# A change to a kernel

A Trainium2 kernel in raw Bass. Each change is traced through the code before it is run; then its result is given, and at the end why.

## The inputs

The reference program's inputs, by name, type and shape:

~~~text
x: float32 [3125, 256]
src: int32 [53125]
dst: int32 [53125]
edge_type_16: int32 [53125]
edge_weight1: float32 [53125, 1]
L0_gnn_W1: float32 [256, 256]
L0_gnn_b1: float32 [256]
L0_gnn_W2: float32 [256, 256]
L0_gnn_b2: float32 [256]
L0_gnn_W3: float32 [256, 256]
L0_gnn_b3: float32 [256]
L0_ffn_Wr: float32 [256, 8]
L0_ffn_br: float32 [8]
L0_ffn_W1: float32 [8, 256, 256]
L0_ffn_b1: float32 [8, 256]
L0_ffn_g1: float32 [8, 256]
L0_ffn_be1: float32 [8, 256]
L0_ffn_m1: float32 [8, 256]
L0_ffn_v1: float32 [8, 256]
L0_ffn_W2: float32 [8, 256, 256]
L0_ffn_b2: float32 [8, 256]
L0_ffn_g2: float32 [8, 256]
L0_ffn_be2: float32 [8, 256]
L0_ffn_m2: float32 [8, 256]
L0_ffn_v2: float32 [8, 256]
L0_ffn_Wo: float32 [8, 256, 256]
L0_ffn_bo: float32 [8, 256]
L1_gnn_weight: float32 [16, 256, 256]
L1_gnn_gate_weight: float32 [16, 256, 1]
L1_ffn_Wr: float32 [256, 8]
L1_ffn_br: float32 [8]
L1_ffn_W1: float32 [8, 256, 512]
L1_ffn_b1: float32 [8, 512]
L1_ffn_W2: float32 [8, 512, 256]
L1_ffn_b2: float32 [8, 256]
L1_ffn_gamma: float32 [256]
L1_ffn_beta: float32 [256]
~~~

## The kernel

This version passes the check below. Parts that the changes do not touch are left out, as marked.

~~~python
from contextlib import ExitStack
import concourse.bass as bass
from concourse import mybir
from concourse.alu_op_type import AluOpType as ALU
F32 = mybir.dt.float32
BF16 = mybir.dt.bfloat16
I32 = mybir.dt.int32
ACT = mybir.ActivationFunctionType
AX_X = mybir.AxisListType.X
P = 128
N_NODES = 3125
N_EDGES = 53125
D = 256
HALVES = D // P
TILES = -(-N_NODES // P)
ROWS = TILES * P
TAIL = N_NODES - (TILES - 1) * P
CHUNK = 5
CHUNKS = TILES // CHUNK
UNITS = -(-CHUNK // 2)
CROWS = CHUNK * P
NH = CROWS // 2
GE = 8
GROUP = GE * P
GROUPS = -(-N_EDGES // GROUP)
GTAIL = N_EDGES - (GROUPS - 1) * GROUP
RING = 4
RELS = 16
E0 = 8
F1 = 512
FT = F1 // P
TOP_K = 2
LN_EPS = 1e-5
BN_EPS = 1e-3
PROLOGUE = 12
FOLLOW = [12, 12, 12, 4, 0]
AGGS = 4
BIG = 4096.0
CAPACITY = float(-(-(N_NODES * 5) // (4 * E0)))
class Steps:
    def __init__(self, eng, sem, turn=0, per_turn=0):
        self.eng, self.sem, self.n, self.base, self.per_turn = eng, sem, 0, turn * per_turn, per_turn
    def done(self, ins):
        ins.then_inc(self.sem, 1)
        self.n += 1
        self.eng.wait_ge(self.sem, self.base + self.n)
    def end(self):
        assert self.n == self.per_turn, self.n
def mix_plan(follow):
    if follow == PROLOGUE:
        return 3, (0, 2, 3, 4, 5, 6, 7), 2
    return (3, (), follow - 3) if follow else (0, (), 0)
def streamed(c, n):
    real = N_NODES - (CHUNKS - 1) * CROWS if isinstance(c, int) and c == CHUNKS - 1 else CROWS
    return min(NH, real - n * NH)
def build(nc, a, out):
    with ExitStack() as ctx:
        _build(nc, a, out, ctx)
def _build(nc, a, out, ctx):
    def sb(name, shape, dt=F32):
        return ctx.enter_context(nc.sbuf_tensor(name, shape, dt))
    def sem(name):
        return ctx.enter_context(nc.semaphore(name))
    gcn_table = [nc.dram_tensor(f"gcn_table{l}", (ROWS, D), F32).ap() for l in range(3)]
    rel_table = nc.dram_tensor("rel_table", (N_NODES * RELS, D), F32).ap()
# ... lines 66 to 72 left out
    xs = sb("xs", [P, HALVES, CROWS])
    stage = union[:, 0:8192].rearrange("p (s r f) -> p s r f", s=2, r=RELS)
    hh = union[:, 0:5120].rearrange("p (s m n) -> p s m n", s=2, m=FT)
    lo1h = union[:, 0:1024].bitcast(BF16).rearrange("p (s w j) -> p s w j", s=2, j=GE)
    hi1h = union[:, 1024:1024 + GE * TILES].bitcast(BF16).rearrange("p (s w j) -> p s w j", s=2, j=GE)
    values = rows[:, 0:2, :].bitcast(BF16).rearrange("p u (w j) -> p (u w) j", j=GE)
    gspread = union[:, 1536:1792].rearrange("p (k q) -> p k q", k=2)
    edge_i = union[:, 2048:6144].bitcast(I32).rearrange("p (k e) -> p k e", k=4)
    edge_f = union[:, 6144:10240].rearrange("p (k e) -> p k e", k=4)
    gw = sb("gw", [P, 3, HALVES, D])
    gb = sb("gb", [P, 3, D])
    weights = sb("weights", [P, 3, E0 * HALVES * D])
    wa, wb, wc = (weights[:, i, :].rearrange("p (e k f) -> p e k f", e=E0, k=HALVES) for i in range(3))
    rw = weights[:, 0:2, :].rearrange("p k (r f) -> p k r f", r=RELS)
    rg = sb("rg", [P, HALVES, RELS])
    s1 = weights[:, 2, 0:2048].rearrange("p (s k f) -> p s k f", s=TOP_K, k=HALVES)
    s2 = weights[:, 2, 2048:4096].rearrange("p (s k f) -> p s k f", s=TOP_K, k=FT)
# ... lines 90 to 96 left out
    dstc = sb("dstc", [P, GROUPS, GE])
    wgtc = sb("wgtc", [P, GROUPS, GE])
    scratch = xn[:, :, :].rearrange("p t f -> p (t f)")
    tmpc = scratch[:, 0:4 * GROUPS * GE].rearrange("p (k g j) -> p k g j", k=4, j=GE)
# ... lines 101 to 105 left out
    rel_dst = sb("rel_dst", [P, GROUPS, GE])
    idx_src = sb("idx_src", [P, GROUPS + RING, GE], I32)
    idx_rel = sb("idx_rel", [P, GROUPS + RING, GE], I32)
    src_f = sb("src_f", [P, GROUPS, GE])
    idx_ring = sb("idx_ring", [P, AGGS, RING, GE], I32)
    base0 = sb("base0", [P, GROUPS])
    base_f = sb("base_f", [P, GROUPS])
# ... lines 113 to 124 left out
    br0 = sb("br0", [1, E0])
    rout = sb("rout", [P, CHUNK, E0])
    rtmp = sb("rtmp", [P, CHUNK])
    bnp = sb("bnp", [80, 2, P])
    bnc = sb("bnc", [P, 2, 5, 16])
    bn_s = sb("bn_s", [P, 2, 16])
    bn_t = sb("bn_t", [P, 2, 16])
    gates = sb("gates", [P, TILES, RELS])
    wr1 = sb("wr1", [P, HALVES, E0])
    small = sb("small", [1, 12, E0])
    iota8 = sb("iota8", [1, E0])
    sel_i = sb("sel_i", [1, 4], I32)
    mean_t = sb("mean_t", [P, HALVES])
    b1s = union[0:FT, 5120:5376].rearrange("p (s f) -> p s f", s=TOP_K)
    b1c = sb("b1c", [P, TOP_K, FT])
    b2s = union[0:1, 5376:5888].rearrange("p (s f) -> p s f", s=TOP_K)
    wsel = sb("wsel", [P, TOP_K])
    b2m = union[0:1, 5888:6400].rearrange("p (s f) -> p s f", s=2)
    b2_all = gb[:, 0, :]
    gam = sb("gam", [P, D])
    bet = sb("bet", [P, D])
    ps = ctx.enter_context(nc.psum_tensor("ps", [P, 8, 512], F32))
    ld_edges, ld_x, ld_gcn, ld_mix, ld_rel, ld_mix2 = (sem("ld_" + n) for n in ("edges", "x", "gcn", "mix", "rel", "mix2"))
    consts = sem("consts")
    once_steps, mix_steps, back_steps, out_steps = (
        sem(n) for n in ("once_steps", "mix_steps", "back_steps", "out_steps"))
    edges_f = sem("edges_f")
    edges_tr = sem("edges_tr")
    gstat_ready = sem("gstat_ready")
    gspread_mm = sem("gspread_mm")
    plan_ready = sem("plan_ready")
    deg_in, deg_sd, gcn_added, bo_added = sem("deg_in"), sem("deg_sd"), sem("gcn_added"), sem("bo_added")
    hist_1h, hist_mm, hist_done = sem("hist_1h"), sem("hist_mm"), sem("hist_done")
    ln_var = [sem(f"ln_var{i}") for i in range(5)]
    ln_sd = [sem(f"ln_sd{i}") for i in range(5)]
    ln_row = [sem(f"ln_row{i}") for i in range(4)]
    tr_mm = [sem(f"tr_mm{i}") for i in range(6)]
    tr_ev = [sem(f"tr_ev{i}") for i in range(6)]
    table_out = [sem(f"table_out{i}") for i in range(4)]
    idx_copied = [sem(f"idx_copied{i}") for i in range(AGGS)]
    gathered = [[sem(f"gathered{i}_{s}") for s in range(RING)] for i in range(AGGS)]
    onehot_ready = [sem(f"onehot_ready{i}") for i in range(AGGS)]
    group_mm = [sem(f"group_mm{i}") for i in range(AGGS)]
    agg_added = [sem(f"agg_added{i}") for i in range(AGGS)]
    pass_base = [sem(f"pass_base{i}") for i in range(AGGS)]
    groups_issued = sem("groups_issued")
    xs_copied, agg_done = sem("xs_copied"), sem("agg_done")
    y_mm, y_ev = sem("y_mm"), sem("y_ev")
    gelu_done, row_ready, rows_free = sem("gelu_done"), sem("row_ready"), sem("rows_free")
    rout_mm, rout_max, rout_exp, rout_ready = (sem("rout_" + n) for n in ("mm", "max", "exp", "ready"))
    ld_bo = sem("ld_bo")
    bn_tr, bn_var, bn_sd, bn_ready = (sem("bn_" + n) for n in ("tr", "var", "sd", "ready"))
    l1_mm, l1_ev, l2_mm, l2_ev, yo_mm, yo_ev = (sem(n) for n in ("l1_mm", "l1_ev", "l2_mm", "l2_ev", "yo_mm", "yo_ev"))
    xr_copied = sem("xr_copied")
    gate_mm, gate_ready = sem("gate_mm"), sem("gate_ready")
    rel_mm, rel_ev_a, rel_ev_v, rel_out = sem("rel_mm"), sem("rel_ev_a"), sem("rel_ev_v"), [sem("rel_out0"), sem("rel_out1")]
    back_mm, back_ev = sem("back_mm"), sem("back_ev")
    rows_copied, beta_added, fin_scaled = sem("rows_copied"), sem("beta_added"), sem("fin_scaled")
    mean_mm, mean_ev, log_mm, exp_in, exp_out = (sem(n) for n in ("mean_mm", "mean_ev", "log_mm", "exp_in", "exp_out"))
    sel_ready, sel_ld1, sel_ld2, sel_tr, sel_ev, wsel_in, wsel_mm = (
        sem(n) for n in ("sel_ready", "sel_ld1", "sel_ld2", "sel_tr", "sel_ev", "wsel_in", "wsel_mm"))
    b2_ready, b2_mm, b2_copied, b2_added, w2_scaled = (
        sem(n) for n in ("b2_ready", "b2_mm", "b2_copied", "b2_added", "w2_scaled"))
    hid_mm, hid_ev, fo_mm, fo_ev, fin_ready, out_done = (
        sem(n) for n in ("hid_mm", "hid_ev", "fo_mm", "fo_ev", "fin_ready", "out_done"))
    block = ctx.enter_context(nc.Block())
    @block.sync
    def _(sp):
        for k, name in enumerate(("dst", "src", "edge_type_16")):
            sp.wait_ge(consts, 4)
            sp.dma_start(edge_i[0:GROUPS - 1, k, :],
                         a[name][0:(GROUPS - 1) * GROUP].rearrange("(g e) -> g e", g=GROUPS - 1)).then_inc(ld_edges, 16)
            sp.dma_start(edge_i[GROUPS - 1:GROUPS, k, 0:GTAIL],
                         a[name][(GROUPS - 1) * GROUP:N_EDGES].rearrange("(g e) -> g e", g=1)).then_inc(ld_edges, 16)
        sp.dma_start(edge_f[0:GROUPS - 1, 3, :], a["edge_weight1"][0:(GROUPS - 1) * GROUP, :]
                     .rearrange("(g e) o -> g (e o)", g=GROUPS - 1)).then_inc(ld_edges, 16)
        sp.dma_start(edge_f[GROUPS - 1:GROUPS, 3, 0:GTAIL], a["edge_weight1"][(GROUPS - 1) * GROUP:N_EDGES, :]
                     .rearrange("(g e) o -> g (e o)", g=1)).then_inc(ld_edges, 16)
        sp.dma_start(x_res[:, 0:TILES - 1, :],
                     a["x"][0:(TILES - 1) * P, :].rearrange("(t p) f -> p t f", p=P)).then_inc(ld_x, 16)
        sp.dma_start(x_res[0:TAIL, TILES - 1, :], a["x"][(TILES - 1) * P:N_NODES, :]).then_inc(ld_x, 16)
        for l in range(3):
            sp.dma_start(gw[:, l, :, :], a[f"L0_gnn_W{l + 1}"].rearrange("(k p) f -> p k f", p=P)).then_inc(ld_gcn, 16)
            sp.dma_start(gb[:, l, :], a[f"L0_gnn_b{l + 1}"].partition_broadcast(P)).then_inc(ld_gcn, 16)
        for w, name in ((wa, "L0_ffn_W1"), (wb, "L0_ffn_W2"), (wc, "L0_ffn_Wo")):
            for e in range(E0):
                sp.dma_start(w[:, e, :, :], a[name][e].rearrange("(k p) f -> p k f", p=P)).then_inc(ld_mix, 16)
        for q, names in enumerate((("b1", "g1", "be1", "m1", "v1"), ("b2", "g2", "be2", "m2", "v2"))):
            for n, name in enumerate(names):
                sp.dma_start(bnp[n * 16:(n + 1) * 16, q, :],
                             a["L0_ffn_" + name].rearrange("e (h p) -> (e h) p", p=P)).then_inc(ld_mix, 16)
        sp.dma_start(wr0[:, :, :], a["L0_ffn_Wr"].rearrange("(k p) e -> p k e", p=P)).then_inc(ld_mix, 16)
        sp.dma_start(br0[:, :], a["L0_ffn_br"].rearrange("(o e) -> o e", o=1)).then_inc(ld_mix, 16)
        for k in range(HALVES):
            sp.dma_start(rg[:, k, :], a["L1_gnn_gate_weight"][:, k * P:(k + 1) * P, :].rearrange("r p o -> p (r o)"),
                         allow_slow_non_contiguous=True).then_inc(ld_rel, 16)
# ... lines 221 to 224 left out
        def chunk_out(table, c, src, done):
            sp.dma_start(table[bass.ds(c * CROWS, CROWS), :].rearrange("(u p) f -> p u f", p=P), src).then_inc(done, 16)
# ... lines 227 to 245 left out
        def rel_rows(k, s, real=P):
            sp.wait_ge(rel_ev_a, k * 4 + 8)
            sp.wait_ge(rel_ev_v, k * 4 + 8)
            sp.dma_start(rel_table[bass.ds(k * P * RELS, real * RELS), :].rearrange("(p r) f -> p r f", r=RELS),
                         stage[0:real, s, :, :]).then_inc(rel_out[s], 16)
        with sp.Fori(0, TILES // 2) as k2:
            rel_rows(k2 * 2, 0)
            rel_rows(k2 * 2 + 1, 1)
        rel_rows(TILES - 1, 0, TAIL)
        sp.wait_ge(sel_ready, 1)
        chosen = [sp.value_load(sel_i[0:1, s:s + 1], min_val=0, max_val=E0 - 1) for s in range(TOP_K)]
        for s, e in enumerate(chosen):
            sp.dma_start(s1[:, s, :, :], a["L1_ffn_W1"][bass.ds(e, 1), :, :]
                         .rearrange("o (k p) f -> p (o k) f", p=P)).then_inc(sel_ld1, 16)
            sp.dma_start(b1s[:, s, :], a["L1_ffn_b1"][bass.ds(e, 1), :]
                         .rearrange("o (k p) -> (o k) p", p=P)).then_inc(sel_ld1, 16)
        for s, e in enumerate(chosen):
            sp.dma_start(s2[:, s, :, :], a["L1_ffn_W2"][bass.ds(e, 1), :, :]
                         .rearrange("o (k p) f -> p (o k) f", p=P)).then_inc(sel_ld2, 16)
            sp.dma_start(b2s[:, s, :], a["L1_ffn_b2"][bass.ds(e, 1), :]).then_inc(sel_ld2, 16)
        with sp.Fori(0, TILES - 1) as k:
            sp.wait_ge(fin_ready, k + 1)
            sp.dma_start(out[bass.ds(k * P, P), :], x_res[:, k, :]).then_inc(out_done, 16)
        sp.wait_ge(fin_ready, TILES)
        sp.dma_start(out[(TILES - 1) * P:N_NODES, :], x_res[0:TAIL, TILES - 1, :]).then_inc(out_done, 16)
        sp.wait_ge(out_done, 16 * TILES)
    @block.gpsimd
    def _(g):
        g.memset(edge_i[:, 0, :], -1).then_inc(consts, 1)
        g.memset(edge_i[:, 1:4, :], 0).then_inc(consts, 1)
        g.memset(edge_f[:, 3, :], 0.0).then_inc(consts, 1)
        g.memset(x_res[:, TILES - 1, :], 0.0).then_inc(consts, 1)
        g.memset(xt[:, :, ROWS:], 0.0).then_inc(consts, 1)
        g.iota(iota_w[:, :], [[1, P]], base=0, channel_multiplier=0,
               allow_small_or_imprecise_dtypes=True).then_inc(consts, 1)
        g.iota(iota8[:, :], [[1, E0]], base=0, channel_multiplier=0,
               allow_small_or_imprecise_dtypes=True).then_inc(consts, 1)
        g.memset(ones[:, :], 1.0).then_inc(consts, 1)
        g.memset(zero_bf[:, :], 0.0).then_inc(consts, 1)
        g.wait_ge(consts, 8)
        g.affine_select(out=ident[:, :], in_=ones[:, :], compare_op=ALU.is_equal, fill=0.0,
                        base=0, pattern=[[-1, P]], channel_multiplier=1).then_inc(consts, 1)
        g.affine_select(out=row_mask[:, :], in_=ones[:, 0:TILES], compare_op=ALU.is_ge, fill=0.0,
                        base=N_NODES - 1, pattern=[[-P, TILES]], channel_multiplier=-1).then_inc(consts, 1)
        g.memset(zero_f[:, :], 0.0).then_inc(consts, 1)
        for l in range(AGGS):
            table = gcn_table[l] if l < 3 else rel_table
            if l == 0:
                g.wait_ge(plan_ready, 1)
                passes = g.value_load(npass[0:1, 0:1], min_val=1, max_val=26)
            if l == 3:
                g.wait_ge(tr_ev[4], CHUNK + TILES)
                for s in range(2):
                    g.tensor_copy(xr[:, s, :, :], xt[:, :, s * P:(s + 1) * P]).then_inc(xr_copied, 1)
                with g.Fori(1, TILES // 2) as k2:
                    for s in range(2):
                        k = k2 * 2 + s
                        g.wait_ge(rel_mm, (k - 1) * 8)
                        g.tensor_copy(xr[:, s, :, :], xt[:, :, bass.ds(k * P, P)]).then_inc(xr_copied, 1)
                g.wait_ge(rel_mm, (TILES - 2) * 8)
                g.tensor_copy(xr[:, 0, :, :], xt[:, :, ROWS - P:ROWS]).then_inc(xr_copied, 1)
                g.wait_ge(rel_out[0], 16 * (TILES // 2 + 1))
                g.wait_ge(rel_out[1], 16 * (TILES // 2))
            else:
                g.wait_ge(table_out[l], 16 * CHUNKS)
            if l > 0:
                g.wait_ge(agg_done, l)
            with g.Fori(0, passes) as m:
                with g.Fori(0, GROUPS // RING) as i:
                    for s in range(RING):
                        g.wait_ge(idx_copied[l], m * GROUPS + i * RING + s + 1)
                        g.sem_inc(groups_issued, 1)
                        for j in range(GE):
                            g.indirect_dma_start(
                                out=ring[:, s, j, :], out_offset=None, in_=table[:, :],
                                in_offset=bass.IndirectOffsetOnAxis(ap=idx_ring[:, l, s, j:j + 1], axis=0),
                            ).then_inc(gathered[l][s], 16)
        g.wait_ge(ld_mix2, 64)
        with g.Fori(0, CHUNKS) as c:
            for u in range(CHUNK):
                k = c * CHUNK + u
                g.wait_ge(ln_row[3], k + 1)
                g.tensor_tensor(x_res[:, k, :], x_res[:, k, :], bet[:, :], ALU.add).then_inc(beta_added, 1)
        g.wait_ge(b2_copied, 1)
        with g.Fori(0, CHUNKS) as c:
            for u in range(CHUNK):
                k = c * CHUNK + u
                g.wait_ge(rows_copied, k + 1)
                g.tensor_tensor(xn[:, k, :], xn[:, k, :], b2_all[:, :], ALU.add).then_inc(b2_added, 1)
    @block.tensor
    def _(pe):
        pe.wait_ge(consts, 12)
        for l in range(AGGS):
            pe.sem_inc(group_mm[l], 3)
        for k in range(4):
            pe.wait_ge(edges_f, min(k + 1, 3))
            if k == 3:
                pe.wait_ge(ld_edges, 16 * 8)
            for j in range(GE):
                mm = pe.transpose(ps[:, k, j * GROUPS:(j + 1) * GROUPS],
                                  edge_f[0:GROUPS, k, j * P:(j + 1) * P], ident[0:GROUPS, 0:GROUPS])
            mm.then_inc(edges_tr, 1)
        pe.wait_ge(gstat_ready, 1)
        pe.matmul(ps[:, 4, 0:GROUPS], gspread[0:GROUPS, 0, :], ident[0:GROUPS, 0:GROUPS], start=True, stop=True)
        pe.matmul(ps[:, 5, 0:GROUPS], gspread[0:GROUPS, 1, :], ident[0:GROUPS, 0:GROUPS],
                  start=True, stop=True).then_inc(gspread_mm, 1)
        deg = ps[:, 6, 0:TILES]
        pe.sem_inc(hist_mm, 2)
        pe.matmul(deg, zero_bf[:, :], zero_bf[:, 0:TILES], start=True, stop=False, skip_group_check=True)
        with pe.Fori(0, GROUPS // 2) as i:
            for s in range(2):
                pe.wait_ge(hist_1h, i * 2 + s + 1)
                for j in range(GE):
                    mm = pe.matmul(deg, lo1h[:, s, :, j], hi1h[:, s, :, j], start=False, stop=False,
                                   skip_group_check=True)
                mm.then_inc(hist_mm, 1)
        pe.matmul(deg, zero_bf[:, :], zero_bf[:, 0:TILES], start=False, stop=True,
                  skip_group_check=True).then_inc(hist_done, 1)
        def transposes(tile, ready, which, c, first=0):
            for u in range(CHUNK):
                k = c * CHUNK + u
                pe.wait_ge(ready, k + (first + 1))
                pe.wait_ge(tr_ev[which], k + 1)
                for h in range(HALVES):
                    mm = pe.transpose(ps[:, u, h * P:(h + 1) * P], tile(u)[:, h * P:(h + 1) * P], ident[:, :])
                mm.then_inc(tr_mm[which], 1)
        def chunk_row(u):
            return rows[:, u, :]
        pe.wait_ge(plan_ready, 1)
        for c in range(CHUNKS):
            transposes(lambda u: xn[:, c * CHUNK + u, :], ln_row[0], 0, c)
        pe.wait_ge(ld_mix, 16 * (3 * E0 + 12))
        for q in range(2):
            mm = pe.transpose(ps[:, 5, q * 80:(q + 1) * 80], bnp[:, q, :], ident[0:80, 0:80])
        mm.then_inc(bn_tr, 1)
        passes = pe.value_load(npass[0:1, 0:1], min_val=1, max_val=26)
        ordered = pe.value_load(npass[0:1, 1:2], min_val=0, max_val=1)
        pe.wait_ge(ld_gcn, 16 * 6)
        pe.wait_ge(bn_ready, 1)
        def group(l, t, turn, s):
            pe.wait_ge(gathered[l][s], (turn + 1) * (16 * GE))
            pe.wait_ge(onehot_ready[l], t + 1)
            pe.wait_ge(agg_added[l], t + 2)
            for h in range(HALVES):
                for j in range(GE):
                    mm = pe.matmul(ps[:, 7, h * P:(h + 1) * P], ring[:, s, j, h * P:(h + 1) * P],
                                   onehot[:, s % 2, j, :], start=(j == 0), stop=(j == GE - 1))
            mm.then_inc(group_mm[l], 1)
        def groups(l, t0, n):
            with pe.Fori(0, n // RING) as i:
                for s in range(RING):
                    group(l, t0 + i * RING + s, t0 // RING + i, s)
        def y_products(l, c):
            pe.wait_ge(xs_copied, l * CHUNKS + 1 + c)
            pe.wait_ge(tr_ev[l + 1 if l < 2 else 4], c * CHUNK + CHUNK)
            for u in range(CHUNK):
                if u % 2 == 0:
                    pe.wait_ge(y_ev, c * CHUNK + (l * TILES + min(u + 2, CHUNK)))
                for h in range(HALVES):
                    mm = pe.matmul(ps[:, 4 + u // 2, (u % 2) * D:(u % 2 + 1) * D], xs[:, h, u * P:(u + 1) * P],
                                   gw[:, l, h, :], start=(h == 0), stop=(h == 1))
                if u % 2 == 1 or u == CHUNK - 1:
                    mm.then_inc(y_mm, 1)
        def gcn_chunk(l, c, _):
            y_products(l, c)
            transposes(chunk_row, row_ready, l + 1, c, l * TILES)
        def experts_out(t, e):
            pe.wait_ge(l2_ev, t * 2 + 4)
            for u in range(CHUNK):
                if u % 2 == 0:
                    pe.wait_ge(yo_ev, t * CHUNK + min(u + 2, CHUNK))
                for h in range(HALVES):
                    mm = pe.matmul(ps[:, 4 + u // 2, (u % 2) * D:(u % 2 + 1) * D], h2[:, h, u * P:(u + 1) * P],
                                   wc[:, e, h, :], start=(h == 0), stop=(h == 1))
                if u % 2 == 1 or u == CHUNK - 1:
                    mm.then_inc(yo_mm, 1)
# ... lines 422 to 488 left out
        def stage_of(l, chunk):
            with pe.If_eq(pe.to_reg(ordered), 1):
                groups(l, 0, PROLOGUE)
                with pe.Fori(0, 3) as c:
                    t0, turn = c * PROLOGUE + PROLOGUE, (c + 1) * (PROLOGUE // RING)
                    chunk(l, c, (t0, turn, FOLLOW[0]))
                    if chunk is not mix_chunk:
                        done = RING if chunk is back_chunk else 0
                        with pe.Fori(0, (FOLLOW[0] - done) // RING) as i:
                            for s in range(RING):
                                group(l, t0 + done + i * RING + s, turn + done // RING + i, s)
                for c in (3, 4):
                    t0 = PROLOGUE * (c + 1) if c == 3 else GROUPS
                    chunk(l, c, (t0, t0 // RING, FOLLOW[c]))
                    if chunk is gcn_chunk:
# ... lines 504 to 517 left out
        for k in range(TILES):
            for h in range(HALVES):
                mm = pe.matmul(ps[:, 7, k * RELS:(k + 1) * RELS], xt[:, h, k * P:(k + 1) * P], rg[:, h, :],
                               start=(h == 0), stop=(h == 1))
        mm.then_inc(gate_mm, 1)
        pe.wait_ge(gate_ready, 1)
        def rel_products(k, s):
            pe.wait_ge(xr_copied, k + 1)
            for r in range(RELS // 2):
                pe.wait_ge(rel_ev_v if r % 2 else rel_ev_a, k * 4 + r // 2 + 1)
                for h in range(HALVES):
                    mm = pe.matmul(ps[:, (r % 2) * 4 + r // 2, :], xr[:, s, h, :],
                                   rw[:, h, 2 * r:2 * r + 2, :].rearrange("p r f -> p (r f)"),
                                   start=(h == 0), stop=(h == 1))
                mm.then_inc(rel_mm, 1)
# ... lines 533 to 556 left out
        def experts_chunk(c):
# ... lines 558 to 571 left out
            for u in range(CHUNK):
                if u % 2 == 0:
                    pe.wait_ge(fo_ev, c * CHUNK + min(u + 2, CHUNK))
                acc = ps[:, 4 + u // 2, (u % 2) * D:(u % 2 + 1) * D]
                for s in range(TOP_K):
# ... lines 577 to 583 left out
            experts_chunk(c)
        experts_chunk(CHUNKS - 1)
    @block.scalar
    def _(act):
        for i in range(6):
            act.sem_inc(tr_ev[i], CHUNK)
        act.sem_inc(l2_ev, 2)
        act.sem_inc(hid_ev, 2)
        act.sem_inc(rel_ev_a, 4)
        def evacuate(which, c, dst):
            for u in range(CHUNK):
                k = c * CHUNK + u
                act.wait_ge(tr_mm[which], k + 1)
                act.activation(dst(k, u), ps[:, u, 0:D].rearrange("p (h n) -> p h n", h=HALVES),
                               ACT.Copy).then_inc(tr_ev[which], 1)
        def into_xt(k, u):
            return xt[:, :, bass.ds(k * P, P)]
        def into_xs(k, u):
            return xs[:, :, u * P:(u + 1) * P]
        def ln_sqrt(i, c):
            act.wait_ge(ln_var[i], c + 1)
            act.activation(rstd[:, :], rstd[:, :], ACT.Sqrt).then_inc(ln_sd[i], 1)
        act.wait_ge(deg_in, 1)
        act.activation(dinv[:, :], dinv[:, :], ACT.Sqrt).then_inc(deg_sd, 1)
        act.wait_ge(ln_var[0], CHUNKS)
        act.activation(rstd0[:, :], rstd0[:, :], ACT.Sqrt).then_inc(ln_sd[0], 1)
        with act.Fori(0, CHUNKS) as c:
            evacuate(0, c, into_xt)
        act.wait_ge(bn_var, 1)
        act.activation(bn_s[:, :, :], bn_s[:, :, :], ACT.Sqrt).then_inc(bn_sd, 1)
        for l in range(2):
            with act.Fori(0, CHUNKS) as c:
                for u in range(CHUNK):
                    k = c * CHUNK + u
                    act.wait_ge(y_ev, k + (l * TILES + CHUNK + 1))
                    act.activation(rows[:, u, :], rows[:, u, :], ACT.Gelu_apprx_tanh).then_inc(gelu_done, 1)
                evacuate(l + 1, c, into_xt)
        with act.Fori(0, CHUNKS) as c:
            ln_sqrt(1, c)
            evacuate(3, c, into_xs)
            act.wait_ge(rout_max, c + 1)
            act.activation(rout[:, :, :], rout[:, :, :], ACT.Exp).then_inc(rout_exp, 1)
            for e in range(E0):
                t = c * E0 + e
                for layer, (mm, ev, h) in enumerate(((l1_mm, l1_ev, h1), (l2_mm, l2_ev, h2))):
# ... lines 629 to 636 left out
        act.wait_ge(gate_mm, 1)
        act.activation(gates[:, :, :].rearrange("p t r -> p (t r)"), ps[:, 7, 0:TILES * RELS],
                       ACT.Sigmoid).then_inc(gate_ready, 1)
        act.wait_ge(gate_ready, 1)
        def rel_evac(k, s):
            for r in range(0, RELS // 2, 2):
                act.wait_ge(rel_mm, k * 8 + r + 1)
                for q in range(2):
                    rel = 2 * r + q
                    ins = act.activation(stage[:, s, rel, :], ps[:, r // 2, q * D:(q + 1) * D], ACT.Copy,
                                         scale=gates[:, k, rel:rel + 1])
                ins.then_inc(rel_ev_a, 1)
# ... lines 649 to 656 left out
        with act.Fori(0, CHUNKS) as c:
            ln_sqrt(3, c)
            for u in range(CHUNK):
                k = c * CHUNK + u
                act.wait_ge(ln_row[3], k + 1)
                act.activation(rows[:, u, :], xn[:, k, :], ACT.Copy).then_inc(rows_copied, 1)
            evacuate(5, c, into_xt)
            act.wait_ge(mean_mm, c + 1)
# ... lines 665 to 670 left out
        def hidden(c, with_sqrt):
            for s in range(TOP_K):
                for f in range(FT):
                    q = s * FT + f
                    if with_sqrt and q == FT:
                        ln_sqrt(4, c - 1)
                    act.wait_ge(hid_mm, c * (TOP_K * FT) + q + 1)
                    act.activation(hh[:, s, f, :].rearrange("p (n w) -> p n w", n=2),
                                   ps[:, 2 * (q % 2):2 * (q % 2) + 2, 0:NH], ACT.Gelu,
                                   bias=b1c[:, s, f:f + 1]).then_inc(hid_ev, 1)
        hidden(0, False)
        with act.Fori(1, CHUNKS) as c:
            hidden(c, True)
        ln_sqrt(4, CHUNKS - 1)
    @block.vector
    def _(v):
        once = Steps(v, once_steps)
        v.sem_inc(y_ev, CHUNK)
        for i in range(AGGS):
            v.sem_inc(agg_added[i], 2)
        v.sem_inc(yo_ev, CHUNK)
        v.sem_inc(rel_ev_v, 4)
        v.sem_inc(fo_ev, CHUNK)
        v.wait_ge(consts, 12)
        v.wait_ge(ld_edges, 16 * 8)
        for k in range(3):
            v.tensor_copy(edge_f[0:GROUPS, k, :], edge_i[0:GROUPS, k, :]).then_inc(edges_f, 1)
        v.wait_ge(edges_f, 3)
        dst_rows = edge_f[0:GROUPS, 0, :]
        once.done(v.tensor_scalar(tmpe[0:GROUPS, 0, :], dst_rows, 0.0, BIG, ALU.is_lt, ALU.mult))
        once.done(v.tensor_tensor(tmpe[0:GROUPS, 1, :], tmpe[0:GROUPS, 0, :], dst_rows, ALU.add))
        once.done(v.tensor_reduce(gstat[0:GROUPS, 0:1], tmpe[0:GROUPS, 1, :], AX_X, ALU.min))
        once.done(v.tensor_reduce(gstat[0:GROUPS, 1:2], dst_rows, AX_X, ALU.max))
        once.done(v.tensor_tensor(gstat[0:GROUPS, 2:3], gstat[0:GROUPS, 1:2], gstat[0:GROUPS, 0:1], ALU.subtract))
        v.tensor_scalar(gspread[0:GROUPS, 0, :], ones[0:GROUPS, :], gstat[0:GROUPS, 0:1], None, ALU.mult)
        v.tensor_scalar(gspread[0:GROUPS, 1, :], ones[0:GROUPS, :], gstat[0:GROUPS, 2:3], None,
                        ALU.mult).then_inc(gstat_ready, 1)
        def column(k):
            return ps[:, k, 0:GROUPS * GE].rearrange("p (j g) -> p g j", j=GE)
        v.wait_ge(edges_tr, 4)
        once.done(v.tensor_copy(dstc[:, :, :], column(0)))
        once.done(v.tensor_copy(tmpci[:, 2, :, :], dstc[:, :, :]))
        v.tensor_scalar(tmpci[:, 0, :, :], tmpci[:, 2, :, :], P - 1, None, ALU.bitwise_and)
        once.done(v.tensor_scalar(tmpci[:, 1, :, :], tmpci[:, 2, :, :], 7, None, ALU.arith_shift_right))
        v.tensor_copy(values[:, :, :], iota_w[:, :].unsqueeze(2).to_broadcast([P, P, GE]))
        once.done(v.tensor_copy(digits[:, :, :, :], tmpci[:, 0:2, :, :]))
        with v.Fori(0, GROUPS // 2) as i:
            for s in range(2):
                n = i * 2 + s
                v.wait_ge(hist_mm, n + 1)
                v.tensor_tensor(lo1h[:, s, :, :], digits[:, 0, n, :].unsqueeze(1).to_broadcast([P, P, GE]),
                                values[:, :, :], ALU.is_equal)
                v.tensor_tensor(hi1h[:, s, :, :], digits[:, 1, n, :].unsqueeze(1).to_broadcast([P, TILES, GE]),
                                values[:, 0:TILES, :], ALU.is_equal).then_inc(hist_1h, 1)
        def row_moments(steps, src, c, st=stats[:, :, :], hf=half[:, :]):
            v.memset(hf, 0.0)
            for u in range(CHUNK):
                ins = v.bn_stats(st[:, u, :], src[:, c * CHUNK + u, :])
            steps.done(ins)
        def row_variance(steps, i, st=stats[:, :, :], mn=mean[:, :], var=rstd[:, :], hf=half[:, :]):
            v.tensor_tensor(mn, st[:, :, 1], st[:, :, 4], ALU.add)
            v.tensor_tensor(var, st[:, :, 2], st[:, :, 5], ALU.add)
            steps.done(v.tensor_tensor(hf, st[:, :, 1], st[:, :, 4], ALU.subtract))
            v.tensor_scalar(mn, mn, 0.5, None, ALU.mult)
            v.tensor_scalar(var, var, 1.0 / D, LN_EPS, ALU.mult, ALU.add)
            steps.done(v.scalar_tensor_tensor(out=hf, in0=hf, scalar=0.25, in1=hf, op0=ALU.mult, op1=ALU.mult))
            v.tensor_tensor(var, var, hf, ALU.add).then_inc(ln_var[i], 1)
        def one_over_sd(steps, i, c):
            v.wait_ge(ln_sd[i], c + 1)
            steps.done(v.reciprocal(rstd[:, :], rstd[:, :]))
        def normalise(i, c, dst):
            for u in range(CHUNK):
                k = c * CHUNK + u
                v.tensor_scalar(dst(k, u), x_res[:, k, :], mean[:, u:u + 1], rstd[:, u:u + 1],
                                ALU.subtract, ALU.mult).then_inc(ln_row[i], 1)
        def into_xn(k, u):
            return xn[:, k, :]
        def into_rows(k, u):
            return rows[:, u, :]
        v.wait_ge(ld_x, 32)
        for c in range(CHUNKS):
            at = slice(c * CHUNK, (c + 1) * CHUNK)
            row_moments(once, x_res, c, stats0[:, at, :], half0[:, at])
            row_variance(once, 0, stats0[:, at, :], mean0[:, at], rstd0[:, at], half0[:, at])
            if c == 0:
                v.wait_ge(hist_done, 1)
                v.tensor_scalar(dinv[:, :], ps[:, 6, 0:TILES], 1.0, None, ALU.add).then_inc(deg_in, 1)
        v.wait_ge(deg_sd, 1)
        once.done(v.reciprocal(dinv[:, :], dinv[:, :]))
        v.wait_ge(ln_sd[0], 1)
        once.done(v.reciprocal(rstd0[:, :], rstd0[:, :]))
        once.done(v.tensor_tensor(rstd0[:, :], rstd0[:, :], dinv[:, :], ALU.mult))
        for k in range(TILES):
            v.tensor_scalar(xn[:, k, :], x_res[:, k, :], mean0[:, k:k + 1], rstd0[:, k:k + 1],
                            ALU.subtract, ALU.mult).then_inc(ln_row[0], 1)
        once.done(v.tensor_copy(wgtc[:, :, :], column(3)))
        once.done(v.tensor_copy(idx_src[:, 0:GROUPS, :], column(1)))
        once.done(v.tensor_copy(src_f[:, :, :], column(1)))
        once.done(v.scalar_tensor_tensor(out=idx_rel[:, 0:GROUPS, :], in0=src_f[:, :, :], scalar=float(RELS),
                                         in1=column(2), op0=ALU.mult, op1=ALU.add))
        for l in range(AGGS):
            v.tensor_copy(idx_ring[:, l, :, :],
                          (idx_src if l < 3 else idx_rel)[:, 0:RING, :]).then_inc(idx_copied[l], RING)
        v.tensor_copy(idx_src[:, GROUPS:, :], idx_src[:, 0:RING, :])
        v.tensor_copy(idx_rel[:, GROUPS:, :], idx_rel[:, 0:RING, :])
        v.wait_ge(gspread_mm, 1)
        v.tensor_copy(base0[:, :], ps[:, 4, 0:GROUPS])
        once.done(v.tensor_copy(span_i[:, :], ps[:, 5, 0:GROUPS]))
        once.done(v.tensor_scalar(base_i[:, :], span_i[:, :], 7, None, ALU.arith_shift_right))
        once.done(v.tensor_copy(base_f[:, :], base_i[:, :]))
        once.done(v.tensor_reduce(npass_f[:, 0:1], base_f[:, :], AX_X, ALU.max))
        v.tensor_scalar(npass_f[:, 1:2], npass_f[:, 0:1], 0.0, None, ALU.is_equal)
        for c in range(CHUNKS - 1):
            once.done(v.tensor_reduce(npass_f[:, 2:3], base0[:, PROLOGUE * (c + 1):GROUPS], AX_X, ALU.min))
            once.done(v.tensor_scalar(npass_f[:, 2:3], npass_f[:, 2:3], float(CROWS * (c + 1)), None, ALU.is_ge))
            once.done(v.tensor_tensor(npass_f[:, 1:2], npass_f[:, 1:2], npass_f[:, 2:3], ALU.mult))
        v.tensor_copy(npass[:, 1:2], npass_f[:, 1:2])
        once.done(v.tensor_scalar(npass[:, 0:1], npass_f[:, 0:1], 1.0, None, ALU.add))
        v.sem_inc(plan_ready, 1)
        v.wait_ge(bn_tr, 1)
        once.done(v.tensor_copy(bnc[:, :, :, :].rearrange("p q n e -> p (q n e)"), ps[:, 5, 0:160]))
        v.tensor_scalar(bn_s[:, :, :], bnc[:, :, 4, :], BN_EPS, None, ALU.add).then_inc(bn_var, 1)
        v.wait_ge(bn_sd, 1)
        once.done(v.reciprocal(bn_s[:, :, :], bn_s[:, :, :]))
        once.done(v.tensor_tensor(bn_s[:, :, :], bn_s[:, :, :], bnc[:, :, 1, :], ALU.mult))
        once.done(v.tensor_tensor(bn_t[:, :, :], bnc[:, :, 0, :], bnc[:, :, 3, :], ALU.subtract))
        once.done(v.tensor_tensor(bn_t[:, :, :], bn_t[:, :, :], bn_s[:, :, :], ALU.mult))
        v.tensor_tensor(bn_t[:, :, :], bn_t[:, :, :], bnc[:, :, 2, :], ALU.add).then_inc(bn_ready, 1)
        passes = v.value_load(npass[0:1, 0:1], min_val=1, max_val=26)
        ordered = v.value_load(npass[0:1, 1:2], min_val=0, max_val=1)
        def onehots(l, n, t, s):
            v.wait_ge(group_mm[l], t + 2)
            if l < 3:
                ins = v.tensor_tensor(onehot[:, s % 2, :, :], rel_dst[:, n, :].unsqueeze(2).to_broadcast([P, GE, P]),
                                      iota_w[:, :].unsqueeze(1).to_broadcast([P, GE, P]), ALU.is_equal)
            else:
                for j in range(GE):
                    ins = v.tensor_scalar(onehot[:, s % 2, j, :], iota_w[:, :], rel_dst[:, n, j:j + 1],
                                          wgtc[:, n, j:j + 1], ALU.is_equal, ALU.mult)
            ins.then_inc(onehot_ready[l], 1)
        def add(l, n, t, s):
            first = v.value_load(base_i[0:1, bass.ds(n, 1)], min_val=0, max_val=ROWS)
            v.wait_ge(group_mm[l], t + 4)
            v.wait_ge(agg_added[l], t + 2)
            window = xt[:, :, bass.ds(first, P)]
            v.tensor_tensor(window, ps[:, 7, 0:D].rearrange("p (h n) -> p h n", h=HALVES),
                            window, ALU.add).then_inc(agg_added[l], 1)
            idx = idx_src if l < 3 else idx_rel
            v.tensor_copy(idx_ring[:, l, s % RING, :], idx[:, n + RING, :]).then_inc(idx_copied[l], 1)
        def set_window(l, m):
            v.wait_ge(pass_base[l], m * 3 + 1)
            v.tensor_copy(base_i[:, :], base_f[:, :]).then_inc(pass_base[l], 1)
            v.tensor_tensor(rel_dst[:, :, :], dstc[:, :, :],
                            base_f[:, :].unsqueeze(2).to_broadcast([P, GROUPS, GE]),
                            ALU.subtract).then_inc(pass_base[l], 1)
        def groups(l, turns, m):
            with v.Fori(0, turns) as i:
                for s in range(RING):
                    v.wait_ge(pass_base[l], m * 3 + 3)
                    onehots(l, i * RING + s, m * GROUPS + i * RING + s, s)
                    add(l, i * RING + s, m * GROUPS + i * RING + s, s)
        def prepare(l, t0, n):
            if not isinstance(t0, int) or t0 + n < GROUPS:
                onehots(l, t0 + n, t0 + n, n)
        def one_group(l, t0, n):
            prepare(l, t0, n + 1)
            add(l, t0 + n, t0 + n, n)
        def copy_sums(l, c):
            v.tensor_copy(xs[:, :, :], xt[:, :, bass.ds(c * CROWS, CROWS)]).then_inc(xs_copied, 1)
        def layer_row(l, c, u):
            k = c * CHUNK + u
            v.wait_ge(y_mm, c * UNITS + (l * CHUNKS * UNITS + u // 2 + 1))
            v.scalar_tensor_tensor(out=rows[:, u, :], in0=ps[:, 4 + u // 2, (u % 2) * D:(u % 2 + 1) * D],
                                   scalar=dinv[:, bass.ds(k, 1)], in1=gb[:, l, :],
                                   op0=ALU.mult, op1=ALU.add).then_inc(y_ev, 1)
        def gcn_chunk(l, c, _):
            v.wait_ge(tr_ev[l + 1], c * CHUNK + CHUNK)
            v.wait_ge(rows_free, c + (l * CHUNKS + 1))
            copy_sums(l, c)
            for u in range(CHUNK):
                layer_row(l, c, u)
            for u in range(CHUNK):
                k = c * CHUNK + u
                v.wait_ge(gelu_done, k + (l * TILES + 1))
                v.tensor_scalar(rows[:, u, :], rows[:, u, :], dinv[:, bass.ds(k, 1)], None,
                                ALU.mult).then_inc(row_ready, 1)
        def mix_chunk(l, c, first):
# ... lines 858 to 916 left out
            normalise(2, c, into_rows)
            for n in range(n0 + 1 if after > 1 else n0, n0 + after):
                if n > n0 + 1:
                    prepare(l, t0, n + 1)
# ... lines 921 to 946 left out
        def stage_of(l, chunk):
            v.tensor_copy(base_f[:, :], base0[:, :]).then_inc(pass_base[l], 1)
            with v.If_eq(v.to_reg(ordered), 1):
# ... lines 950 to 964 left out
                for c in (3, 4):
                    t0 = PROLOGUE * (c + 1) if c == 3 else GROUPS
                    v.wait_ge(agg_added[l], t0 + 2)
                    chunk(l, c, (t0, 0, FOLLOW[c]))
# ... lines 969 to 972 left out
            with v.Else():
                with v.Fori(0, passes) as m:
                    set_window(l, m)
                    groups(l, GROUPS // RING, m)
                    v.tensor_scalar(base_f[:, :], base_f[:, :], float(P), float(ROWS), ALU.add,
                                    ALU.min).then_inc(pass_base[l], 1)
                with v.Fori(0, CHUNKS) as c:
                    v.wait_ge(agg_added[l], passes * GROUPS + 2)
# ... lines 981 to 991 left out
        def rel_evac(k, s):
            for r in range(1, RELS // 2, 2):
                v.wait_ge(rel_mm, k * 8 + r + 1)
                for q in range(2):
                    rel = 2 * r + q
                    ins = v.tensor_scalar(stage[:, s, rel, :], ps[:, 4 + r // 2, q * D:(q + 1) * D],
                                          gates[:, k, rel:rel + 1], None, ALU.mult)
                ins.then_inc(rel_ev_v, 1)
# ... lines 1000 to 1015 left out
        def row(i, n=E0, at=0):
            return small[:, i, at:at + n]
        def softmax(i):
            once.done(v.tensor_reduce(row(2, 1), row(1), AX_X, ALU.max))
            v.tensor_scalar(row(1), row(1), row(2, 1), None, ALU.subtract).then_inc(exp_in, 1)
            v.wait_ge(exp_out, i + 1)
            once.done(v.tensor_reduce(row(2, 1), row(1), AX_X, ALU.add))
            once.done(v.reciprocal(row(2, 1), row(2, 1)))
            once.done(v.tensor_scalar(row(1), row(1), row(2, 1), None, ALU.mult))
        once.done(v.tensor_tensor(row(1), ps[0:1, 6, 0:E0], row(0), ALU.add))
        softmax(0)
        once.done(v.tensor_scalar(row(3), row(1), float(N_NODES), CAPACITY, ALU.mult, ALU.max))
        once.done(v.reciprocal(row(3), row(3)))
        once.done(v.tensor_scalar(row(3), row(3), CAPACITY, None, ALU.mult))
        once.done(v.tensor_tensor(row(1), row(1), row(3), ALU.mult))
        softmax(1)
        v.tensor_scalar(row(6), iota8[:, :], -1.0, float(E0), ALU.mult, ALU.add)
        for s in range(TOP_K):
            once.done(v.tensor_reduce(row(4, 1, s), row(1), AX_X, ALU.max))
            once.done(v.tensor_scalar(row(5), row(1), row(4, 1, s), None, ALU.is_equal))
            once.done(v.tensor_tensor(row(5), row(5), row(6), ALU.mult))
            once.done(v.tensor_reduce(row(7, 1), row(5), AX_X, ALU.max))
            once.done(v.tensor_scalar(row(7, 1, 1 + s), row(7, 1), -1.0, float(E0), ALU.mult, ALU.add))
            once.done(v.tensor_scalar(row(5), iota8[:, :], row(7, 1, 1 + s), -2.0, ALU.is_equal, ALU.mult))
            once.done(v.tensor_tensor(row(1), row(1), row(5), ALU.add))
# ... lines 1041 to 1083 left out
_INS = ["x", "src", "dst", "edge_type_16", "edge_weight1",
# ... lines 1085 to 1089 left out
def kernel(**inputs):
# ... lines 1091 to 1095 left out
    for name in _INS:
        arr = np.ascontiguousarray(inputs[name])
        arrays["in_" + name] = arr
        aps[name] = nc.dram_tensor("in_" + name, arr.shape, mybir.dt.from_np(arr.dtype), kind="ExternalInput").ap()
    result = nc.dram_tensor("result", (N_NODES, D), F32, kind="ExternalOutput").ap()
# ... lines 1101 to 1104 left out
~~~

## The check

Each version is built for the chip and then run in the instruction-level simulator with its race detector on. The run must end, and the outputs must be finite and agree with the reference within bounds. A version can fail by a data race, a semaphore race, a deadlock, NaN or inf, wrong values, a read of memory that it has not written, or a refusal by the build. The simulator fills memory that was never written with NaN and refuses most reads of bytes that still belong to an earlier tile.

## Change 1, to the kernel above

~~~diff
--- before.py
+++ after.py
@@ -144,13 +144,15 @@
     gam = sb("gam", [P, D])
     bet = sb("bet", [P, D])
     ps = ctx.enter_context(nc.psum_tensor("ps", [P, 8, 512], F32))
+    ld_dst = sem("ld_dst")
     ld_edges, ld_x, ld_gcn, ld_mix, ld_rel, ld_mix2 = (sem("ld_" + n) for n in ("edges", "x", "gcn", "mix", "rel", "mix2"))
     consts = sem("consts")
     once_steps, mix_steps, back_steps, out_steps = (
         sem(n) for n in ("once_steps", "mix_steps", "back_steps", "out_steps"))
-    edges_f = sem("edges_f")
+    dst_f, edges_f = sem("dst_f"), sem("edges_f")
     edges_tr = sem("edges_tr")
     gstat_ready = sem("gstat_ready")
+    cols_copied, idx_made, rel_idx = sem("cols_copied"), sem("idx_made"), sem("rel_idx")
     gspread_mm = sem("gspread_mm")
     plan_ready = sem("plan_ready")
     deg_in, deg_sd, gcn_added, bo_added = sem("deg_in"), sem("deg_sd"), sem("gcn_added"), sem("bo_added")
@@ -190,12 +192,13 @@
     block = ctx.enter_context(nc.Block())
     @block.sync
     def _(sp):
+        sp.wait_ge(consts, 4)
         for k, name in enumerate(("dst", "src", "edge_type_16")):
-            sp.wait_ge(consts, 4)
+            loaded = ld_edges if k else ld_dst
             sp.dma_start(edge_i[0:GROUPS - 1, k, :],
-                         a[name][0:(GROUPS - 1) * GROUP].rearrange("(g e) -> g e", g=GROUPS - 1)).then_inc(ld_edges, 16)
+                         a[name][0:(GROUPS - 1) * GROUP].rearrange("(g e) -> g e", g=GROUPS - 1)).then_inc(loaded, 16)
             sp.dma_start(edge_i[GROUPS - 1:GROUPS, k, 0:GTAIL],
-                         a[name][(GROUPS - 1) * GROUP:N_EDGES].rearrange("(g e) -> g e", g=1)).then_inc(ld_edges, 16)
+                         a[name][(GROUPS - 1) * GROUP:N_EDGES].rearrange("(g e) -> g e", g=1)).then_inc(loaded, 16)
         sp.dma_start(edge_f[0:GROUPS - 1, 3, :], a["edge_weight1"][0:(GROUPS - 1) * GROUP, :]
                      .rearrange("(g e) o -> g (e o)", g=GROUPS - 1)).then_inc(ld_edges, 16)
         sp.dma_start(edge_f[GROUPS - 1:GROUPS, 3, 0:GTAIL], a["edge_weight1"][(GROUPS - 1) * GROUP:N_EDGES, :]
@@ -271,9 +274,10 @@
         sp.wait_ge(out_done, 16 * TILES)
     @block.gpsimd
     def _(g):
-        g.memset(edge_i[:, 0, :], -1).then_inc(consts, 1)
-        g.memset(edge_i[:, 1:4, :], 0).then_inc(consts, 1)
-        g.memset(edge_f[:, 3, :], 0.0).then_inc(consts, 1)
+        g.memset(edge_i[32:64, 0, GTAIL:], -1).then_inc(consts, 1)
+        g.memset(edge_i[32:64, 1:3, GTAIL:], 0).then_inc(consts, 1)
+        g.memset(edge_f[32:64, 3, GTAIL:], 0.0).then_inc(consts, 1)
+        g.wait_ge(consts, 3)
         g.memset(x_res[:, TILES - 1, :], 0.0).then_inc(consts, 1)
         g.memset(xt[:, :, ROWS:], 0.0).then_inc(consts, 1)
         g.iota(iota_w[:, :], [[1, P]], base=0, channel_multiplier=0,
@@ -288,6 +292,12 @@
         g.affine_select(out=row_mask[:, :], in_=ones[:, 0:TILES], compare_op=ALU.is_ge, fill=0.0,
                         base=N_NODES - 1, pattern=[[-P, TILES]], channel_multiplier=-1).then_inc(consts, 1)
         g.memset(zero_f[:, :], 0.0).then_inc(consts, 1)
+        g.wait_ge(cols_copied, 2)
+        g.tensor_copy(idx_src[:, 0:GROUPS, :], src_f[:, :, :]).then_inc(idx_made, 1)
+        g.wait_ge(idx_made, 1)
+        g.tensor_copy(idx_src[:, GROUPS:, :], idx_src[:, 0:RING, :]).then_inc(idx_made, 1)
+        for l in range(3):
+            g.tensor_copy(idx_ring[:, l, :, :], idx_src[:, 0:RING, :]).then_inc(idx_copied[l], RING)
         for l in range(AGGS):
             table = gcn_table[l] if l < 3 else rel_table
             if l == 0:
@@ -338,9 +348,12 @@
         for l in range(AGGS):
             pe.sem_inc(group_mm[l], 3)
         for k in range(4):
-            pe.wait_ge(edges_f, min(k + 1, 3))
+            if k == 0:
+                pe.wait_ge(dst_f, 1)
+            elif k < 3:
+                pe.wait_ge(edges_f, k)
             if k == 3:
-                pe.wait_ge(ld_edges, 16 * 8)
+                pe.wait_ge(ld_edges, 16 * 6)
             for j in range(GE):
                 mm = pe.transpose(ps[:, k, j * GROUPS:(j + 1) * GROUPS],
                                   edge_f[0:GROUPS, k, j * P:(j + 1) * P], ident[0:GROUPS, 0:GROUPS])
@@ -372,6 +385,8 @@
         def chunk_row(u):
             return rows[:, u, :]
         pe.wait_ge(plan_ready, 1)
+        pe.wait_ge(rel_idx, 1)
+        pe.wait_ge(cols_copied, 2)
         for c in range(CHUNKS):
             transposes(lambda u: xn[:, c * CHUNK + u, :], ln_row[0], 0, c)
         pe.wait_ge(ld_mix, 16 * (3 * E0 + 12))
@@ -603,6 +618,13 @@
         def ln_sqrt(i, c):
             act.wait_ge(ln_var[i], c + 1)
             act.activation(rstd[:, :], rstd[:, :], ACT.Sqrt).then_inc(ln_sd[i], 1)
+        act.wait_ge(ld_edges, 16 * 6)
+        for k in (1, 2):
+            act.activation(edge_f[0:GROUPS, k, :], edge_i[0:GROUPS, k, :], ACT.Copy).then_inc(edges_f, 1)
+        act.wait_ge(edges_tr, 4)
+        for k, dst in ((1, src_f), (3, wgtc)):
+            act.activation(dst[:, :, :], ps[:, k, 0:GROUPS * GE].rearrange("p (j g) -> p g j", j=GE),
+                           ACT.Copy).then_inc(cols_copied, 1)
         act.wait_ge(deg_in, 1)
         act.activation(dinv[:, :], dinv[:, :], ACT.Sqrt).then_inc(deg_sd, 1)
         act.wait_ge(ln_var[0], CHUNKS)
@@ -692,10 +714,9 @@
         v.sem_inc(rel_ev_v, 4)
         v.sem_inc(fo_ev, CHUNK)
         v.wait_ge(consts, 12)
-        v.wait_ge(ld_edges, 16 * 8)
-        for k in range(3):
-            v.tensor_copy(edge_f[0:GROUPS, k, :], edge_i[0:GROUPS, k, :]).then_inc(edges_f, 1)
-        v.wait_ge(edges_f, 3)
+        v.wait_ge(ld_dst, 32)
+        v.tensor_copy(edge_f[0:GROUPS, 0, :], edge_i[0:GROUPS, 0, :]).then_inc(dst_f, 1)
+        v.wait_ge(dst_f, 1)
         dst_rows = edge_f[0:GROUPS, 0, :]
         once.done(v.tensor_scalar(tmpe[0:GROUPS, 0, :], dst_rows, 0.0, BIG, ALU.is_lt, ALU.mult))
         once.done(v.tensor_tensor(tmpe[0:GROUPS, 1, :], tmpe[0:GROUPS, 0, :], dst_rows, ALU.add))
@@ -707,7 +728,7 @@
                         ALU.mult).then_inc(gstat_ready, 1)
         def column(k):
             return ps[:, k, 0:GROUPS * GE].rearrange("p (j g) -> p g j", j=GE)
-        v.wait_ge(edges_tr, 4)
+        v.wait_ge(edges_tr, 1)
         once.done(v.tensor_copy(dstc[:, :, :], column(0)))
         once.done(v.tensor_copy(tmpci[:, 2, :, :], dstc[:, :, :]))
         v.tensor_scalar(tmpci[:, 0, :, :], tmpci[:, 2, :, :], P - 1, None, ALU.bitwise_and)
@@ -763,16 +784,6 @@
         for k in range(TILES):
             v.tensor_scalar(xn[:, k, :], x_res[:, k, :], mean0[:, k:k + 1], rstd0[:, k:k + 1],
                             ALU.subtract, ALU.mult).then_inc(ln_row[0], 1)
-        once.done(v.tensor_copy(wgtc[:, :, :], column(3)))
-        once.done(v.tensor_copy(idx_src[:, 0:GROUPS, :], column(1)))
-        once.done(v.tensor_copy(src_f[:, :, :], column(1)))
-        once.done(v.scalar_tensor_tensor(out=idx_rel[:, 0:GROUPS, :], in0=src_f[:, :, :], scalar=float(RELS),
-                                         in1=column(2), op0=ALU.mult, op1=ALU.add))
-        for l in range(AGGS):
-            v.tensor_copy(idx_ring[:, l, :, :],
-                          (idx_src if l < 3 else idx_rel)[:, 0:RING, :]).then_inc(idx_copied[l], RING)
-        v.tensor_copy(idx_src[:, GROUPS:, :], idx_src[:, 0:RING, :])
-        v.tensor_copy(idx_rel[:, GROUPS:, :], idx_rel[:, 0:RING, :])
         v.wait_ge(gspread_mm, 1)
         v.tensor_copy(base0[:, :], ps[:, 4, 0:GROUPS])
         once.done(v.tensor_copy(span_i[:, :], ps[:, 5, 0:GROUPS]))
@@ -787,6 +798,13 @@
         v.tensor_copy(npass[:, 1:2], npass_f[:, 1:2])
         once.done(v.tensor_scalar(npass[:, 0:1], npass_f[:, 0:1], 1.0, None, ALU.add))
         v.sem_inc(plan_ready, 1)
+        v.wait_ge(cols_copied, 2)
+        v.scalar_tensor_tensor(out=idx_rel[:, 0:GROUPS, :], in0=src_f[:, :, :], scalar=float(RELS),
+                               in1=column(2), op0=ALU.mult, op1=ALU.add).then_inc(rel_idx, 1)
+        v.wait_ge(rel_idx, 1)
+        v.tensor_copy(idx_ring[:, 3, :, :], idx_rel[:, 0:RING, :]).then_inc(idx_copied[3], RING)
+        v.tensor_copy(idx_rel[:, GROUPS:, :], idx_rel[:, 0:RING, :])
+        v.wait_ge(idx_made, 2)
         v.wait_ge(bn_tr, 1)
         once.done(v.tensor_copy(bnc[:, :, :, :].rearrange("p q n e -> p (q n e)"), ps[:, 5, 0:160]))
         v.tensor_scalar(bn_s[:, :, :], bnc[:, :, 4, :], BN_EPS, None, ALU.add).then_inc(bn_var, 1)
~~~

### Trace

1. The diff in order.
- Semaphores: `ld_dst`, `dst_f`, `cols_copied`, `idx_made`, `rel_idx` are new.
- sync: one `wait_ge(consts, 4)`; the two dst loads increment `ld_dst`, the other six loads `ld_edges`.
- gpsimd: the memsets shrink to partitions 32:64, columns GTAIL onward, and slot 3 of `edge_i` is dropped; `wait_ge(consts, 3)` is added.
- gpsimd: builds `idx_src`, its tail and `idx_ring[:, 0..2]`.
- PE: transpose waits use `dst_f`, `edges_f`, `ld_edges` 96; `rel_idx` and `cols_copied` are awaited before the xn transposes.
- ACT: casts src and type into `edge_f`; copies banks 1 and 3 to `src_f` and `wgtc`.
- Vector: casts dst only, waits `edges_tr` 1, loses the index block, and builds `idx_rel`, its tail and `idx_ring[:, 3]` after `plan_ready`.

2. Padding. GROUPS = 52 and GTAIL = 53125 - 51*1024 = 901. Loads fill rows 0..50 fully and row 51 columns 0..900. Missing is row 51, columns 901..1023, which lies inside 32:64. Readers take `[0:GROUPS]`, rows 0..51. All read bytes in slots 0, 1, 2 and in `edge_f` slot 3 are written, with dst -1 and the rest 0 as before. The printed code never reads slot 3 of `edge_i`. A start at partition 32 is a quadrant start.

3. Do memset and load collide on rows 32..50, columns 901 onward? sync waits for `consts` 4 before its first load. The Pool increments 1, 2, 3, waits for 3, then issues the x_res memset, so value 4 implies that the three edge memsets have completed. The Trainium skill warns that Pool cores are not mutually ordered, but instruction completion requires all eight. The x_res increment precedes the xt one in the Pool's strict FIFO. Closed. The total is still 12, and `ones` is still the eighth, as `wait_ge(consts, 8)` needs.

4. Load counts. dst has 2 DMAs, 32, matching `wait_ge(ld_dst, 32)`. src and type have 4 and weight 2, so 96 = 16 * 6. Each wait is for the full total, so no partial count can mislead it.

5. Casts. Vector writes `edge_f` slot 0, increments `dst_f`, waits, then reads. ACT writes slots 1 and 2 after 96; the memset tail reaches ACT through consts, sync and the load. PE at k=0 waits `dst_f` 1, k=1 `edges_f` 1, k=2 `edges_f` 2, k=3 the loads. ACT Copy works in fp32, and src below 3125 and types are exact. The old `wait_ge(edges_f, 3)` leaves with its third increment; no printed waiter still wants 3.

6. Does Vector now overwrite what ACT or PE still reads? `gspread` is union 1536:1792, `lo1h` 0:1024, `hi1h` 1024:1224, `values` is in `rows`; `edge_i` starts at 2048 and `edge_f` ends at 10240. `tmpci` follows from `scratch`, the storage of xn, as far as its name and `tmpc` show. The definitions of `tmpe` and `digits` are left out; whether either lies over `edge_i` cannot be seen, so no fault is claimed. The histogram's first trip waits `hist_mm` 1, incremented by PE after the four transposes have been dispatched; that write is to 0:1224 in any case.

7. PSUM. Vector reads bank 0 after `edges_tr` 1 while PE writes banks 1, 2, 3: separate banks. ACT reads banks 1 and 3 after `edges_tr` 4 while PE moves to 4, 5, 6. Vector reads bank 2 after `cols_copied` 2, which follows `edges_tr` 4 through ACT. The Trainium skill states collisions by bank and quadrant, and no two engines meet in one here.

8. Reuse of banks 0..4 by the xn transposes. PE waits `plan_ready`, after Vector's reads of bank 0 (`once.done`), of bank 4 (`base0`, followed by later `once.done` waits) and of bank 5. `rel_idx` 1 covers the bank 2 read, `cols_copied` 2 covers banks 1 and 3. Without those two lines this would be a race; with them each read is finished.

9. Index tables. The Pool waits `cols_copied` 2, writes `idx_src[0:52]`, waits `idx_made` 1, then writes the tail and three ring slices from finished rows. Both operands are SBUF, so the Pool ban on PSUM is not touched. Vector writes `idx_rel`, waits `rel_idx` 1, then copies slots 0..3 and the tail. Its tail is read far later by `add` at l=3, after waits on later Vector steps such as the bnc copy. Vector waits `idx_made` 2 before any `add` reads `idx_src[:, n + RING]`; at n=51 that is index 55, the last of 56. `wgtc` is read on Vector after its `cols_copied` wait.

10. `idx_copied[0..2]` now has two incrementing engines. Can a Vector increment meet a wait meant for the Pool's 4? First trip: the Pool waits 1..4, met by its own increment. Vector's first increment sits in `add` after `group_mm[l]` t+4 = 4, from initial 3 plus PE's first group. That group waits `gathered[l][0]` 128, whose gathers were issued after the Pool saw its own `idx_copied`. So the 4 precedes every Vector increment, and the wait for 5 needs the first `add`. A middle trip, t=20: the wait for 25 needs Vector's 21st increment, from the `add` at t=20 that rewrites slot 0. Last, t=51: waits 52, with 56 the pass's end. The same chain orders the Pool's ring writes before Vector's rewrite. For l=1 and 2 the same holds.

11. Could anything hang? ACT needs loads, then `edges_tr` 4; PE needs `dst_f`, `edges_f` 1 and 2 and loads; Vector needs `ld_dst`. ACT's copies wait for nothing later of Vector's. The Pool needs `cols_copied` only, after its 12 consts. Vector's `deg_sd` wait needs ACT past its copies, which it reaches. PE's `rel_idx` wait needs Vector past `plan_ready`, which waits on `gspread_mm` and earlier work, all before that point in PE's stream. No cycle.

12. Resources. The printed semaphores number roughly 150 with the five new ones, under the 256 on the core, of which some are reserved. No buffer is added. The new `scalar_tensor_tensor` has one PSUM input, within the Vector limit.

13. Weighing. No fault follows from the printed lines. The riskiest access is the xn transposes over banks that ACT and Vector now read late, closed by `pe.wait_ge(rel_idx, 1)` and `pe.wait_ge(cols_copied, 2)`. What remains is the unseen placement of `tmpe` and `digits`, and the two-engine increments of `idx_copied`, which the gather chain orders. The forecast is that the version passes.

Verdict before the run: it passes the check (chance of passing: 84 in 100).

### Result

The version passed the check.

## Why change 1 passed

A near version failed with a data race:

~~~text
RaceCondition: Serialization hazard (Pool instruction with Q7 core 0 writing SBUF partitions 32-47 then Pool instruction with Q7 core 2 writing SBUF partitions 32-47): the earlier instruction is Pool instruction #7 and engine Pool is only synchronized with Pool instructions through #4 when the current instruction issues; two Q7 cores both reading, or both writing, the same 16 SBUF partitions at the same time can corrupt data and hang the Pool engine (seen on trn2 hardware). Make the Pool engine wait for the earlier instruction's completion before it issues the current one.
Earlier instruction:
[cut]
~~~

From that version to this one:

~~~diff
--- before.py
+++ after.py
@@ -150,5 +150,5 @@
     once_steps, mix_steps, back_steps, out_steps = (
         sem(n) for n in ("once_steps", "mix_steps", "back_steps", "out_steps"))
-    edges_f = sem("edges_f")
+    dst_f, edges_f = sem("dst_f"), sem("edges_f")
     edges_tr = sem("edges_tr")
     gstat_ready = sem("gstat_ready")
@@ -278,4 +278,5 @@
         g.memset(edge_i[32:64, 1:3, GTAIL:], 0).then_inc(consts, 1)
         g.memset(edge_f[32:64, 3, GTAIL:], 0.0).then_inc(consts, 1)
+        g.wait_ge(consts, 3)
         g.memset(x_res[:, TILES - 1, :], 0.0).then_inc(consts, 1)
         g.memset(xt[:, :, ROWS:], 0.0).then_inc(consts, 1)
@@ -348,5 +349,8 @@
             pe.sem_inc(group_mm[l], 3)
         for k in range(4):
-            pe.wait_ge(edges_f, min(k + 1, 3))
+            if k == 0:
+                pe.wait_ge(dst_f, 1)
+            elif k < 3:
+                pe.wait_ge(edges_f, k)
             if k == 3:
                 pe.wait_ge(ld_edges, 16 * 6)
@@ -712,6 +716,6 @@
         v.wait_ge(consts, 12)
         v.wait_ge(ld_dst, 32)
-        v.tensor_copy(edge_f[0:GROUPS, 0, :], edge_i[0:GROUPS, 0, :]).then_inc(edges_f, 1)
-        v.wait_ge(edges_f, 1)
+        v.tensor_copy(edge_f[0:GROUPS, 0, :], edge_i[0:GROUPS, 0, :]).then_inc(dst_f, 1)
+        v.wait_ge(dst_f, 1)
         dst_rows = edge_f[0:GROUPS, 0, :]
         once.done(v.tensor_scalar(tmpe[0:GROUPS, 0, :], dst_rows, 0.0, BIG, ALU.is_lt, ALU.mult))
~~~

The place that could most easily have broken is the Pool's switch from narrow to full memsets. `g.memset(edge_f[32:64, 3, GTAIL:], 0.0)` starts at partition 32, so its core 0 writes partitions 32-47. `g.memset(x_res[:, TILES - 1, :], 0.0)` starts at 0, so its core 2 writes those same partitions. The bytes differ, but the rule, stated by the message, forbids two Q7 cores both writing the same 16 SBUF partitions at the same time.

The GPSIMD page of the Trainium skill supplies the other half: a core starts the next Pool instruction as soon as it finishes its own share, and a semaphore wait holds it. `g.wait_ge(consts, 3)` is that wait. It needs all three narrow memsets complete before the `x_res` memset is issued.

The near version lacked this line and failed with core 0 against core 2 on partitions 32-47. The message cuts off the instructions, so the pair is likely the last narrow memset and the `x_res` memset. In the kernel before the change, all four memsets start at partition 0, so a given core always has the same partitions. The three narrow memsets share start 32 and agree among themselves.

The trace in hindsight. The forecast was right. Recounted: GTAIL 901, 96 = 16 * 6, 12 increments of `consts`, 128 per gather slot, and 153 printed semaphores against "roughly 150". Step 3 met the deciding line but used it only for the order between the memsets and the loads: "value 4 implies that the three edge memsets have completed". Step 2 called partition 32 "a quadrant start" and did not follow it to a shifted core map, so the two-core hazard was never tested. Step 13 therefore put the greatest risk at the `xn` transposes. Step 6 left `tmpe` and `digits` open because their definitions are left out; the pass shows no race there in the simulator. The chip was not run.

To carry over. When a Pool memset is narrowed to start at another partition, map its Q7 cores from the new start, and check for a completion wait or an explicit drain between it and any other Pool instruction in which a different core writes the same 16 partitions, even where the bytes differ.
